# Conditional token mixing and gated feed-forward with ternary octonion-structured weights

A Trainium2 kernel in raw Bass, and a series of changes to it. Each change is traced through the code, then its result is given.

The kernel walks the token rows in NT tiles of 256, each handled as two sub-tiles of 128 rows. SP moves weights, inputs, residuals and outputs; the tensor engine forms the mixing, gate, up and down products in PSUM. ACT applies Silu and writes the high fp16 parts, DVE writes the low parts and combines the products, and Pool builds sums of `h_f` chunks (the rounds `k`) and part of the outputs. The work is software-pipelined: while the chunks of one tile are computed, the previous tile's `h_f` is split, its down product is formed as they end, and the last tile is written out separately. Counting semaphores such as `z_lo_ready`, `wd_ready`, `o_ready` and `residual_loaded` order the engines, several of them starting above zero.

## The inputs

The reference program's inputs, by name, type and shape:

~~~text
x: float32 [32, 64, 1024]
itok_B_0_15: int32 [32]
L0_cond_weights: float32 [16, 64, 64]
L0_ffn_w_gate: float32 [8, 341, 128]
L0_ffn_w_up: float32 [8, 341, 128]
L0_ffn_w_down: float32 [8, 128, 341]
~~~

## The kernel

This version passes the check below. Parts that the changes do not touch are left out, as marked.

~~~python
from contextlib import ExitStack
import concourse.bass as bass
from concourse import mybir
ALU = mybir.AluOpType
ACT = mybir.ActivationFunctionType
F32 = mybir.dt.float32
F16 = mybir.dt.float16
I32 = mybir.dt.int32
AX = mybir.AxisListType
P = 128
TOK = 256
SUB = TOK // P
TRIPLES = [(1, 2, 3), (1, 4, 5), (1, 7, 6), (2, 4, 6), (2, 5, 7), (3, 4, 7), (3, 6, 5)]
GAM = (1, -1, 1, 1)
TAU = (-1, 1, -1, -1)
G2 = (-1, 1)
T2 = (-1, 1)
def octonion_signs():
    s = {(0, 0): 1}
    for i in range(1, 8):
        s[0, i] = 1
        s[i, 0] = 1
# ... lines 23 to 28 left out
RHO = (1, 1, 1, 1, 1, 1, 1, -1)
KAPPA = (1, 1, 1, -1, 1, 1, 1, 1)
F_SIGN = {(0, 0): (1, 1, -1, 1), (0, 1): (1, -1, -1, -1), (1, 0): (-1, 1, 1, -1), (1, 1): (1, 1, -1, -1)}
def parity(n):
    return -1 if bin(n).count("1") % 2 else 1
def weight(*terms):
    return tuple(sorted(terms))
def plan():
    e = octonion_signs()
    part, q, pr, r = {}, {}, {}, {}
    for K in range(4):
        for p in range(4):
            a, b, c, d = e[K][p], e[K][p + 4], e[K + 4][p], e[K + 4][p + 4]
            A = K ^ p
            B = A + 4
            if GAM[K] * a * d == TAU[p]:
                part[K, p] = (A, a)
                r[0, K, p] = (weight((B, b), (A, -a * TAU[p])), p + 4)
                r[1, K, p] = (weight((B, c), (A, -a * GAM[K])), p)
            else:
                part[K, p] = (B, b * TAU[p])
                r[0, K, p] = (weight((A, a), (B, -b * TAU[p])), p)
                r[1, K, p] = (weight((A, d), (B, -b * GAM[K])), p + 4)
    for a in range(2):
        for b in range(2):
            X, Y = part[2 * a, 2 * b], part[2 * a, 2 * b + 1]
            Z, W = part[2 * a + 1, 2 * b], part[2 * a + 1, 2 * b + 1]
            if X[0] == W[0] and G2[a] * X[1] * W[1] == T2[b]:
                q[a, b] = weight(X)
                pr[2 * a, b] = (weight(Y, (X[0], -T2[b] * X[1])), 2 * b + 1)
                pr[2 * a + 1, b] = (weight(Z, (X[0], -G2[a] * X[1])), 2 * b)
            else:
                q[a, b] = weight((Y[0], T2[b] * Y[1]))
                pr[2 * a, b] = (weight(X, (Y[0], -T2[b] * Y[1])), 2 * b)
                pr[2 * a + 1, b] = (weight(W, (Y[0], -G2[a] * Y[1])), 2 * b + 1)
    for K in range(4):
        for h in range(2):
            total = {}
            def add(w, f, i):
                for j, s in w:
                    total[j, i] = total.get((j, i), 0) + s * f
            def add_s(w, f, p):
                add(w, f, p)
                add(w, f * TAU[p], p + 4)
            f = GAM[K] if h else 1
            g = G2[K // 2] if K % 2 else 1
            for b in range(2):
                add_s(q[K // 2, b], f * g, 2 * b)
                add_s(q[K // 2, b], f * g * T2[b], 2 * b + 1)
                add_s(pr[K, b][0], f, pr[K, b][1])
            for p in range(4):
                add(*(r[h, K, p][0], 1, r[h, K, p][1]))
            k = K + 4 * h
            assert {x: v for x, v in total.items() if v} == {(i ^ k, i): e[k][i] for i in range(8)}
    return q, pr, r
def down_plan():
    e = octonion_signs()
    corr = {}
    for h in range(2):
        for v in range(2):
            for K in range(4):
                for p in range(4):
                    j = K ^ p
                    given = RHO[K + 4 * h] * KAPPA[p + 4 * v] * F_SIGN[h, v][j] * sum(
                        parity(K & r) * parity(j & r) * parity(p & r) for r in range(4)) // 4
                    if given != e[K + 4 * h][p + 4 * v]:
                        assert (h, v, p) not in corr
                        corr[h, v, p] = (K, weight((j + 4 * (h ^ v), 8 * e[K + 4 * h][p + 4 * v])))
            assert sorted(corr[h, v, p][0] for p in range(4)) == [0, 1, 2, 3]
    return corr
def build(nc, x, cond, cond_w, w_gate, w_up, w_down, out):
    NB, C, D = x.shape
    H8, D8 = w_gate.shape[1], w_gate.shape[2]
    NT = NB * C // TOK
    BPT = TOK // C
    assert D8 == P and D == 8 * P and 2 * C == P and w_down.shape == (8, P, H8)
    WIN = [0, P, H8 - P]
    DUP = 2 * P - WIN[2]
    NQ = len(WIN)
    CHUNKS = [(K, w) for w in range(NQ) for K in range(4)]
    NC = len(CHUNKS)
    NU = NC // 2
    NR = 2 * NQ
    NOP = 14
    HALF = D // 2
    TOP = float(2 ** 12)
    Y_AFTER = {2: 0, 4: 1, 6: 2, 8: 3}
    Y_AFTER_FIRST = {6: 0, 7: 1, 8: 2, 9: 3}
    TURN_AFTER = {1: 0, 3: 1, 5: 2}
    Y_MAX_AFTER, Y_CHAIN_AFTER = 9, 10
    BACK_AFTER = (5, 7)
    G_AFTER = 9
    POOL_SLOTS = (5, 7)
    Y_PIECES = [slice(8, 14), slice(0, 4), slice(4, 8)]
    wq, wpr, wr = plan()
    corr = down_plan()
    slots = {weight((j, 1)): j for j in range(8)}
    for w in [*wq.values(), *(v[0] for v in wpr.values()), *(v[0] for v in wr.values())]:
        slots.setdefault(w, len(slots))
    NSLOT = len(slots)
    xr = x.rearrange("b c t -> (b c) t")
    outr = out.rearrange("b c t -> (b c) t")
    with ExitStack() as ctx:
        def sb(name, shape, dt):
            return ctx.enter_context(nc.sbuf_tensor(name, shape, dt))
        def sem(name):
            return ctx.enter_context(nc.semaphore(name))
# ... lines 136 to 159 left out
        ps = ctx.enter_context(nc.psum_tensor("ps", [P, 8, 512], F32))
# ... lines 161 to 174 left out
        def col(n, w=1):
            return small[:, n:n + w]
# ... lines 177 to 185 left out
        Q_BANK, Y_BANK = 6, 7
        def bank_r(s, m):
            return ps[:, 3 * s + m, :].rearrange("p (h t) -> p h t", h=2)
        def bank_pr(s):
            return ps[:, 3 * s + 2, :].rearrange("p (m t) -> p m t", m=2)
        bank_q = ps[:, Q_BANK, :].rearrange("p (m t) -> p m t", m=2)
        def bank_y(T, r):
            n = [Y_BANK, 0, 1, 2][r] if isinstance(T, int) and T == 0 else Y_BANK
            return ps[:, n, :].rearrange("p (i t) -> p i t", i=2)
        total = ps[:, Q_BANK, 0:1]
        def bank_t(n):
            return ps[:, n, :].bitcast(F16).rearrange("p (j d) -> p j d", j=8)
        def down_banks(s):
            return {"c0": ps[:, 3 * s, :].rearrange("p (k o) -> p k o", k=4),
                    "c1": ps[:, 3 * s + 1, :].rearrange("p (k o) -> p k o", k=4),
                    "u0": ps[:, 3 * s + 2, :].rearrange("p (r h o) -> p r h o", r=2, h=2),
                    "u1": ps[:, Q_BANK + s, :].rearrange("p (r h o) -> p r h o", r=2, h=2)}
        gate_loaded = [sem(f"gate_loaded_{w}") for w in range(NQ)]
        up_loaded = sem("up_loaded")
        down_loaded = sem("down_loaded")
        idx_loaded = sem("idx_loaded")
        cond_loaded = sem("cond_loaded")
        x_loaded = sem("x_loaded")
        residual_loaded = sem("residual_loaded")
        out_stored = sem("out_stored")
        ones_set = sem("ones_set")
        ident_set = sem("ident_set")
# ... lines 213 to 253 left out
        z_ready = sem("z_ready")
        z_ready_last = sem("z_ready_last")
        pairs_ready_last = sem("pairs_ready_last")
        z_hi_ready = sem("z_hi_ready")
        z_lo_ready = sem("z_lo_ready")
        parts_read = sem("parts_read")
        last_c_done = sem("last_c_done")
        last_u1_done = sem("last_u1_done")
        down_done = sem("down_done")
        ud_ready = sem("ud_ready")
        wd_ready = sem("wd_ready")
        c_added = sem("c_added")
        w_added = sem("w_added")
        o_ready = sem("o_ready")
        def round_buffer(T, k):
            if isinstance(T, int) and T == NT - 1 and k > 0:
                return x_in[:, k - 1].rearrange("p (r t) -> p r t", r=4) if k < 3 else y_f[:, 4 * k - 12:4 * k - 8]
            return z_f[:]
        def pair_up(eng, add, pairs, k):
            w, v = divmod(k, 2)
            for r0 in range(2):
                signs = [KAPPA[2 * a + 1 + 4 * v] * parity(r0) for a in range(2)]
                a_runs = [(slice(0, 2), signs[0])] if signs[0] == signs[1] else [
                    (slice(a, a + 1), signs[a]) for a in range(2)]
                for a, sign in a_runs:
                    c = 4 * w + 2 * a.start
                    n = a.stop - a.start
                    op = add(pairs[:, a, r0, :], h_f[:, c:c + 2 * n - 1:2, v, :],
                             h_f[:, c + 1:c + 2 * n:2, v, :], sign)
            return op
        def finish_round(add, dst, pairs):
            add(dst[:, 0:2], pairs[:, 0], pairs[:, 1], 1)
            return add(dst[:, 2:4], pairs[:, 0], pairs[:, 1], -1)
        def later(T):
            return not isinstance(T, int) or T > 0
        easy = [w for w, n in slots.items() if n >= 8 and len(w) == 2 and w[0][1] > 0]
        by_pool = [easy[-n:] for n in POOL_SLOTS]
        DVE_SLOTS = [NSLOT - 8 - n for n in POOL_SLOTS]
        g_blocks = []
        for (h, v), f in F_SIGN.items():
            for r in range(4):
                r1, r0 = divmod(r, 2)
                terms = [(4 * (h ^ v) + 2 * a + (r0 ^ (f[2 * a] != f[2 * a + 1])), f[2 * a] * (1, parity(r1))[a])
                         for a in range(2)]
                g_blocks.append((down_u[:, :, v, r, h, :], tuple(terms)))
        g_of_dve = [b for b in g_blocks if b[1][0][1] < 0 and b[1][1][1] < 0]
        g_of_pool = [b for b in g_blocks if b not in g_of_dve]
        def back_to_outputs(eng, T, s, r0, halves=range(2)):
            n = SUB * T + s
            if r0 == 0:
                eng.wait_ge(c_added, n + SUB + 1)
                eng.wait_ge(wd_ready, n + SUB + 1)
            o = o_sb[:, s, :].rearrange("p (h a b o) -> p h a b o", h=2, a=2, b=2)
            for h in halves:
                for k0 in range(2):
                    signs = [RHO[4 * h + 2 * k1 + k0] * parity(k0 & r0) for k1 in range(2)]
                    k1_runs = [(slice(0, 2), signs[0])] if signs[0] == signs[1] else [
                        (slice(k1, k1 + 1), signs[k1]) for k1 in range(2)]
                    for k1, sign in k1_runs:
                        dst = o[:, h, k1, k0, :]
                        last = eng.tensor_tensor(dst, dst, wd_sb[:, k1, r0, h, :],
                                                 ALU.add if sign > 0 else ALU.subtract)
            return last
        block = ctx.enter_context(nc.Block())
        @block.sync
        def _(sp):
            def load_x(T):
                if later(T):
                    sp.wait_ge(y_done, 4 * T)
                sp.dma_start(x_in[:], xr[bass.ds(T * TOK, TOK), :].rearrange("(s p) t -> p s t", p=P)
                             ).then_inc(x_loaded, 16)
            def load_cond(T):
                for b in range(BPT):
                    h = b % 2
                    which = sp.value_load(idx_sb[0:1, bass.ds(T * BPT + b, 1)], min_val=0,
                                          max_val=cond_w.shape[0] - 1)
                    sp.dma_start(cond_bd[C * h:C * h + C, b // 2, C * h:C * h + C],
                                 cond_w[bass.ds(which, 1), :, :].rearrange("a c d -> (a c) d")
                                 ).then_inc(cond_loaded, 16)
            def load_residual(T):
                if later(T):
                    sp.wait_ge(out_stored, 16 * SUB * T)
                sp.dma_start(o_sb[:], xr[bass.ds(T * TOK, TOK), :].rearrange("(s p) t -> p s t", p=P)
                             ).then_inc(residual_loaded, 16)
            def store(T, s):
                sp.wait_ge(o_ready, SUB * T + s + 2)
                sp.dma_start(outr[bass.ds(T * TOK + s * P, P), :], o_sb[:, s, :]).then_inc(out_stored, 16)
            sp.dma_start(idx_sb[:], cond.rearrange("(a b) -> a b", a=1)).then_inc(idx_loaded, 16)
            for w in range(NQ):
                sp.dma_start(raw[0][:, w], w_gate[:, WIN[w]:WIN[w] + P, :].rearrange("j o d -> o j d")
                             ).then_inc(gate_loaded[w], 16)
            load_x(0)
            sp.wait_ge(idx_loaded, 16)
            sp.wait_ge(cond_zeroed, 1)
            load_cond(0)
            for w in range(NQ):
                sp.dma_start(raw[1][:, w], w_up[:, WIN[w]:WIN[w] + P, :].rearrange("j o d -> o j d")
                             ).then_inc(up_loaded, 16)
            sp.dma_start(raw_down, w_down.rearrange("j o d -> o j d")).then_inc(down_loaded, 16)
            load_x(1)
            load_cond(1)
            sp.wait_ge(transposed, 3 * NQ)
            load_residual(0)
            load_x(2)
            load_cond(2)
            store(0, 0)
            with sp.Fori(2, NT - 1) as T:
                load_x(T + 1)
                load_cond(T + 1)
                store(T - 2, 1)
                load_residual(T - 1)
                store(T - 1, 0)
            store(NT - 3, 1)
            load_residual(NT - 2)
            for s in range(SUB):
                store(NT - 2, s)
                sp.wait_ge(out_stored, 16 * (SUB * (NT - 2) + s + 1))
                sp.dma_start(o_sb[:, s, :], xr[bass.ds((NT - 1) * TOK + s * P, P), :]
                             ).then_inc(residual_loaded, 16)
            store(NT - 1, 0)
            for h in range(2):
                sp.wait_ge(o_ready, SUB * NT + h + 1)
                sp.dma_start(outr[bass.ds((NT - 1) * TOK + P, P), h * HALF:(h + 1) * HALF],
                             o_sb[:, 1, h * HALF:(h + 1) * HALF]).then_inc(out_stored, 16)
            sp.wait_ge(out_stored, 16 * (SUB * NT + 1))
        @block.gpsimd
        def _(pool):
            pool.memset(ones[:], 1.0).then_inc(ones_set, 1)
            pool.memset(ones_w2[:], 1.0).then_inc(ones_set, 1)
            pool.memset(ident[:], 0.0).then_inc(ones_set, 1)
# ... lines 384 to 388 left out
            def signed_add(dst, a, b, sign):
                return pool.tensor_tensor(dst, a, b, ALU.add if sign > 0 else ALU.subtract)
            def all_max(T, own_ready, own, everyone, done):
                pool.wait_ge(own_ready, T + 1)
                pool.sem_inc(reduce_due, 1)
                pool.partition_all_reduce(everyone, own, P, bass.bass_isa.ReduceOp.max).then_inc(done, 1)
            def all_max_h(T):
                all_max(T, h_max1_ready, h_max1, h_all, h_all_ready)
            def all_max_y(T):
                all_max(T, y_max_ready, y_max, y_all, y_all_ready)
# ... lines 399 to 410 left out
            def pairs(T, k):
                pool.wait_ge(h_ready, NC * T + 4 * (k // 2) + 4)
                pool.wait_ge(z_ready, NR * T + k + 1)
                pair_up(pool, signed_add, h_pairs, k).then_inc(pairs_ready, 1)
            def finish(T, k):
                pool.wait_ge(pairs_ready, NR * T + k + 1)
                pool.wait_ge(z_lo_ready, NR * T + k + 1)
                finish_round(signed_add, round_buffer(T, k), h_pairs).then_inc(z_ready, 1)
            def even_round_of_last_tile(k):
                T, i = NT - 1, k // 2
                if k == 0:
                    pool.wait_ge(y_done, 4 * NT)
                    pool.wait_ge(y_ready, 3 * NT)
                    pool.wait_ge(z_lo_ready, NR * T + 1)
                pool.wait_ge(z_ready, NR * T + i + 1)
                pair_up(pool, signed_add, h_pairs, k).then_inc(pairs_ready, 1)
                pool.wait_ge(pairs_ready, NR * T + i + 1)
                finish_round(signed_add, round_buffer(T, k), h_pairs).then_inc(z_ready, 1)
            def back(T, s):
                back_to_outputs(pool, T, s, 0).then_inc(w_added, 1)
                pool.wait_ge(w_added, SUB * T + s + 1)
                back_to_outputs(pool, T, s, 1).then_inc(o_ready, 1)
            def first_rounds(T):
                pairs(T, 0)
                finish(T, 0)
                pairs(T, 1)
            def other_rounds(T):
                for k in range(1, NR):
                    finish(T, k)
                    if k + 1 < NR:
                        pairs(T, k + 1)
            def add_terms(dst, get, w):
                (ja, sa), (jb, sb_) = w
                return signed_add(dst, get(ja), get(jb), sb_) if sa > 0 else signed_add(dst, get(jb), get(ja), -1)
            def build_slots(m):
                t = table[m]
                pool.wait_ge(turned, NQ * (m + 1))
                for w in by_pool[m]:
                    add_terms(t[:, slots[w]], lambda j: t[:, j], w).then_inc(slots_by_pool, 1)
            def down_weights():
# ... lines 451 to 453 left out
                for r0 in range(2):
                    signed_add(down_pairs[:, :, r0::2, :], down_t[:, :, 0::2, :], down_t[:, :, 1::2, :],
                               parity(r0)).then_inc(down_paired, 1)
                pool.wait_ge(down_paired, 2)
                for dst, w in g_of_pool:
# ... lines 459 to 471 left out
                sum_y(T + 1)
                all_max_y(T + 1)
                all_max_h(T)
                first_rounds(T)
            other_rounds(NT - 2)
            all_max_h(NT - 1)
            even_round_of_last_tile(0)
            even_round_of_last_tile(2)
            back(NT - 2, 0)
            even_round_of_last_tile(4)
            back(NT - 2, 1)
        @block.scalar
        def _(act):
            def copy_y(T, r):
                act.wait_ge(y_done, 4 * T + r + 1)
                if later(T):
                    act.wait_ge(y_ready, 3 * T)
                act.activation(y_f[:, 2 * r:2 * r + 2, :], bank_y(T, r), ACT.Copy).then_inc(y_copied, 1)
            def y_hi(T, pieces=range(len(Y_PIECES))):
                act.wait_ge(y_chain, 4 * T + 4)
                act.wait_ge(y_summed, 5 * T + 5)
                if later(T):
                    act.wait_ge(products, 3 * NC * T)
                for ops in (Y_PIECES[i] for i in pieces):
                    act.activation(y_op[:, ops, 0, :], y_f[:, ops], ACT.Copy, scale=y_up
                                   ).then_inc(y_hi_ready, 1)
            def h_hi(T, c):
                if c == 0:
                    act.wait_ge(h_chain, 4 * (T + 1))
                    if not (isinstance(T, int) and T == NT - 1):
                        act.wait_ge(down_done, SUB * (T + 1))
                act.activation(h_op[:, c, :, 0, :], h_f[:, c], ACT.Copy, scale=h_up).then_inc(h_hi_ready, 1)
            def z_hi(T, k):
                if not (isinstance(T, int) and T == NT - 1):
                    act.wait_ge(z_ready, NR * T + k + 2)
                elif k % 2 == 0:
                    act.wait_ge(z_ready, NR * T + k // 2 + 2)
                else:
                    act.wait_ge(z_ready_last, k // 2 + 1)
                act.activation(z_op[:, k, 0], round_buffer(T, k), ACT.Copy, scale=h_up).then_inc(z_hi_ready, 1)
            def chunk(T, c):
                n, u = NC * T + c, NU * T + c // 2
                if c % 2 == 0:
                    act.wait_ge(q_done, u + 1)
                    if later(T) or c > 0:
                        act.wait_ge(p_ready, n)
                    act.activation(q_sb[:], bank_q, ACT.Copy).then_inc(q_copied, 1)
                if later(T):
                    h_hi(T - 1, c)
                    if c % 2 == 0:
                        z_hi(T - 1, c // 2)
                if c == 0:
                    act.wait_ge(ffn_scales_set, 2 * (T + 1))
                if c == NC - 1 and not later(T):
                    y_hi(1, range(1))
                act.wait_ge(g_ready, n + 1)
                act.activation(g_sb[:, c % 2], g_sb[:, c % 2], ACT.Silu, scale=gate_scale
                               ).then_inc(silu_ready, 1)
            def copy_down(T, sub_tiles=range(SUB)):
                for s in sub_tiles:
# ... lines 532 to 535 left out
                    act.wait_ge(down_scale_ready, T + 1)
                    act.wait_ge(wd_ready, SUB * T + s + SUB)
                    act.activation(ud_sb[:], down_banks(s)["u1"], ACT.Copy, scale=down_scale
                                   ).then_inc(ud_ready, 1)
            def turned_out(n, dst, w):
                act.wait_ge(transposed, n + 1)
                act.activation(dst, bank_t(w), ACT.Copy).then_inc(turned, 1)
            def sum_abs(n, src, size, dst):
                if n > 0:
                    act.wait_ge(abs_summed, n)
                act.activation(junk[:, 0:size], src, ACT.Abs, accum_out=dst).then_inc(abs_summed, 1)
            act.sem_inc(ud_ready, SUB)
            act.wait_ge(ones_set, 1)
            act.activation(warm, ones[:, 0:1], ACT.Silu)
            for w in range(NQ):
                act.wait_ge(gate_loaded[w], 16)
                sum_abs(w, raw[0][:, w].rearrange("p j d -> p (j d)"), 8 * P, abs_sum[0][:, w:w + 1])
            for r in range(4):
                copy_y(0, r)
            act.wait_ge(up_loaded, 16 * NQ)
            for w in range(NQ):
                sum_abs(NQ + w, raw[1][:, w].rearrange("p j d -> p (j d)"), 8 * P, abs_sum[1][:, w:w + 1])
            for w in range(NQ):
                turned_out(w, table[0][:, 0:8, w, :], 3 + w)
            act.wait_ge(down_loaded, 16)
            sum_abs(2 * NQ, raw_down.rearrange("p j d -> p (j d)"), 8 * H8, abs_sum[2])
            for w in range(NQ):
                turned_out(NQ + w, table[1][:, 0:8, w, :], w)
            y_hi(0)
            for c in range(NC):
                chunk(0, c)
                if c in TURN_AFTER:
# ... lines 568 to 580 left out
            y_hi(1, range(1, len(Y_PIECES)))
            act.wait_ge(down_c_ready, len(corr))
            act.wait_ge(down_g_ready, len(g_of_pool))
            act.wait_ge(down_g_ready_dve, len(g_of_dve))
            with act.Fori(1, NT - 1) as T:
                for c in range(NC):
# ... lines 587 to 605 left out
        def _(dve):
            counts = (8 * H8 * P,) * 3
            def signed_add(dst, a, b, sign):
                return dve.tensor_tensor(dst, a, b, ALU.add if sign > 0 else ALU.subtract)
            def scales(m):
                dve.wait_ge(total_ready, m + 1)
                for dst, f in ((scale[m], 1.0), (half[m], 0.5), (minus_half[m], -0.5)):
                    dve.tensor_scalar(dst, total, f / counts[m], None, ALU.mult).then_inc(scale_ready, 1)
            def ternary(m, dst, src, part=0):
                dve.wait_ge(scale_ready, 3 * (m + 1))
                dve.tensor_scalar(dst, src, minus_half[m], None, ALU.is_lt).then_inc(compared, 1)
                dve.wait_ge(compared, m + part + 1)
                dve.scalar_tensor_tensor(out=dst, in0=src, scalar=half[m], in1=dst, op0=ALU.is_gt,
                                         op1=ALU.subtract).then_inc(tern_ready, 1)
# ... lines 620 to 629 left out
            def build_table(m):
                t = table[m]
                dve.wait_ge(turned, NQ * (m + 1))
                for w, s in slots.items():
                    if s >= 8 and w not in by_pool[m]:
                        combine(t[:, s], lambda j: t[:, j], w).then_inc(slots_built, 1)
            def y_scale(T):
                dve.wait_ge(y_copied, 4 * T + 4)
                dve.tensor_reduce(y_max, y_f[:, 0:8, :], AX.XY, ALU.max, apply_absolute_value=True
                                  ).then_inc(y_max_ready, 1)
# ... lines 640 to 649 left out
            def y_power(T):
                power_of_two(T, y_all_ready, y_all, y_pow, y_down, y_up, y_chain)
            def h_power(T):
                power_of_two(T, h_all_ready, h_all, h_pow, h_down, h_up, h_chain)
                dve.wait_ge(h_chain, 4 * T + 4)
            def ffn_scales(T):
                dve.wait_ge(y_chain, 4 * T + 4)
                if later(T):
                    dve.wait_ge(h_ready, NC * T)
                dve.tensor_scalar(gate_scale, y_down, scale[0], None, ALU.mult).then_inc(ffn_scales_set, 1)
                dve.tensor_scalar(up_scale, y_down, scale[1], None, ALU.mult).then_inc(ffn_scales_set, 1)
            def y_lo(T, pieces):
                dve.wait_ge(y_chain, 4 * T + 4)
                for i in pieces:
                    ops = Y_PIECES[i]
                    dve.wait_ge(y_hi_ready, 3 * T + i + 1)
                    dve.scalar_tensor_tensor(out=y_op[:, ops, 1, :], in0=y_f[:, ops], scalar=y_up,
                                             in1=y_op[:, ops, 0, :], op0=ALU.mult, op1=ALU.subtract
                                             ).then_inc(y_ready, 1)
            def lo_part(dst, src, hi):
                return dve.scalar_tensor_tensor(out=dst, in0=src, scalar=h_up, in1=hi, op0=ALU.mult,
                                                op1=ALU.subtract)
            def h_lo(T, c):
                dve.wait_ge(h_hi_ready, NC * T + c + 1)
                lo_part(h_op[:, c, :, 1, :], h_f[:, c], h_op[:, c, :, 0, :]).then_inc(h_lo_ready, 1)
            def z_lo(T, k):
                dve.wait_ge(z_hi_ready, NR * T + k + 1)
                lo_part(z_op[:, k, 1], round_buffer(T, k), z_op[:, k, 0]).then_inc(z_lo_ready, 1)
            def split_h(w):
                for c in range(4 * w, 4 * w + 4):
                    h_lo(NT - 1, c)
            def split_z(w):
                for k in range(2 * w, 2 * w + 2):
                    z_lo(NT - 1, k)
            def split_window(w):
                split_h(w)
                split_z(w)
            def odd_round_of_last_tile(k):
                i = k // 2
                if i == 0:
                    dve.wait_ge(h_ready, NC * NT)
                    dve.wait_ge(y_done, 4 * NT)
                    dve.wait_ge(y_ready, 3 * NT)
                else:
                    dve.wait_ge(z_ready_last, i)
                pair_up(dve, signed_add, g_sb, k).then_inc(pairs_ready_last, 1)
                dve.wait_ge(pairs_ready_last, i + 1)
                finish_round(signed_add, round_buffer(NT - 1, k), g_sb).then_inc(z_ready_last, 1)
            def add_p(dst, bank, m, K):
                pm = p_sb[:, m:m + 1, :]
                if GAM[K] > 0:
                    return dve.tensor_tensor(dst, bank, pm.broadcast_to([P, 2, TOK]), ALU.add)
                signed_add(dst[:, 0], bank[:, 0], p_sb[:, m], 1)
                return signed_add(dst[:, 1], bank[:, 1], p_sb[:, m], -1)
            def chunk(T, c, with_max):
                n, u = NC * T + c, NU * T + c // 2
                K, s = CHUNKS[c][0], c % 2
                dve.wait_ge(q_copied, u + 1)
                dve.wait_ge(products, 3 * n + 1)
                if c > 0 or later(T):
                    dve.wait_ge(u_ready, n)
                signed_add(p_sb[:], bank_pr(s), q_sb[:], G2[K // 2] if K % 2 else 1).then_inc(p_ready, 1)
                if later(T):
                    h_lo(T - 1, c)
                dve.wait_ge(p_ready, n + 1)
                dve.wait_ge(products, 3 * n + 2)
                if c >= 2 or later(T):
                    dve.wait_ge(h_ready, n - 1)
                add_p(g_sb[:, s], bank_r(s, 0), 0, K).then_inc(g_ready, 1)
                dve.wait_ge(products, 3 * n + 3)
                if c > 0 or later(T):
                    dve.wait_ge(h_ready, n)
                add_p(u_sb[:], bank_r(s, 1), 1, K).then_inc(u_ready, 1)
                if later(T):
                    if c % 2 == 0:
                        z_lo(T - 1, c // 2)
                    dve.wait_ge(h_lo_ready, n - NC + 1)
                    dve.wait_ge(pairs_ready, NR * (T - 1) + 2 * (c // 4) + 2)
                if c == NC - 1 and not later(T):
                    y_lo(1, range(1))
                dve.wait_ge(silu_ready, n + 1)
                dve.wait_ge(u_ready, n + 1)
                dve.scalar_tensor_tensor(out=h_f[:, c], in0=u_sb[:], scalar=up_scale, in1=g_sb[:, s],
                                         op0=ALU.mult, op1=ALU.mult).then_inc(h_ready, 1)
                if with_max:
                    dve.wait_ge(h_ready, n + 1)
                    dve.tensor_reduce(h_max[:, c:c + 1], h_f[:, c], AX.XY, ALU.max, apply_absolute_value=True
                                      ).then_inc(h_max_ready, 1)
            def h_max_of_chunks(tiles):
                dve.wait_ge(h_max_ready, NC * tiles)
                dve.tensor_reduce(h_max1, h_max, AX.X, ALU.max).then_inc(h_max1_ready, 1)
            def h_max_of_tile(T):
                dve.wait_ge(h_ready, NC * (T + 1))
                dve.tensor_reduce(h_max1, h_f[:], AX.XYZ, ALU.max, apply_absolute_value=True
                                  ).then_inc(h_max1_ready, 1)
            def set_down_scale(T):
                if later(T):
                    dve.wait_ge(wd_ready, SUB * (T + 1))
                dve.tensor_scalar(down_scale, h_down, scale[2], 0.25, ALU.mult, ALU.mult).then_inc(down_scale_ready, 1)
            def add_down(T, s):
                n = SUB * T + s
                banks = down_banks(s)
                if s == 0:
                    dve.wait_ge(residual_loaded, 16 * (T + 1))
                    dve.wait_ge(down_scale_ready, T + 1)
                elif isinstance(T, int) and T == NT - 1:
                    dve.wait_ge(residual_loaded, 16 * (T + 2))
                the_last = isinstance(T, int) and (T, s) == (NT - 1, SUB - 1)
                if the_last:
                    dve.wait_ge(last_c_done, 1)
                else:
                    dve.wait_ge(down_done, n + SUB + 1)
                o = o_sb[:, s, :].rearrange("p (h k o) -> p h k o", h=2, k=4)
                for h in range(2):
                    last = dve.scalar_tensor_tensor(out=o[:, h], in0=banks[f"c{h}"], scalar=down_scale,
                                                    in1=o[:, h], op0=ALU.mult, op1=ALU.add)
                last.then_inc(c_added, 1)
                if the_last:
                    dve.wait_ge(down_done, n + SUB + 1)
                dve.wait_ge(ud_ready, n + SUB + 1)
                dve.wait_ge(o_ready, n + 1)
                for k1 in range(2):
                    last = dve.scalar_tensor_tensor(out=wd_sb[:, k1], in0=banks["u0"], scalar=down_scale,
                                                    in1=ud_sb[:], op0=ALU.mult,
                                                    op1=ALU.subtract if k1 else ALU.add)
                last.then_inc(wd_ready, 1)
            dve.sem_inc(wd_ready, SUB)
            dve.sem_inc(c_added, SUB)
            dve.sem_inc(z_lo_ready, 1)
            dve.sem_inc(o_ready, 1)
            scales(0)
            ternary(0, tern[0], raw[0])
# ... lines 782 to 808 left out
            set_down_scale(0)
            def back(T, s, r0):
                if r0 == 1:
                    dve.wait_ge(w_added, SUB * T + s + 1)
                back_to_outputs(dve, T, s, r0).then_inc(o_ready if r0 else w_added, 1)
            def tile(T):
                for c in range(NC):
# ... lines 816 to 826 left out
                add_down(T - 1, 0)
                for r0 in range(2):
                    back(T - 1, 0, r0)
                add_down(T - 1, 1)
                set_down_scale(T)
            tile(1)
            with dve.Fori(2, NT - 1) as T:
                tile(T)
            for c in range(NC):
                chunk(NT - 1, c, with_max=True)
                if c in BACK_AFTER:
                    back(NT - 3, SUB - 1, BACK_AFTER.index(c))
            h_max_of_chunks(2)
            odd_round_of_last_tile(1)
            h_power(NT - 1)
            odd_round_of_last_tile(3)
            add_down(NT - 2, 0)
            split_window(0)
            odd_round_of_last_tile(5)
            split_window(1)
            split_h(2)
            add_down(NT - 2, 1)
            set_down_scale(NT - 1)
            split_z(2)
            add_down(NT - 1, 0)
            for r0 in range(2):
                back(NT - 1, 0, r0)
            add_down(NT - 1, 1)
            for h in range(2):
                back_to_outputs(dve, NT - 1, 1, 0, range(h, h + 1)).then_inc(w_added, 1)
                dve.wait_ge(w_added, SUB * NT + h)
                back_to_outputs(dve, NT - 1, 1, 1, range(h, h + 1)).then_inc(o_ready, 1)
        @block.tensor
        def _(pe):
            def sum_abs(m):
                pe.wait_ge(abs_summed, min(3 * m + 3, 7))
                if m < 2:
                    for w in range(NQ):
                        mm = pe.matmul(total, (ones_w2 if w == NQ - 1 else ones)[:], abs_sum[m][:, w:w + 1],
                                       start=(w == 0), stop=(w == NQ - 1))
                else:
                    mm = pe.matmul(total, ones[:], abs_sum[m], start=True, stop=True)
                mm.then_inc(total_ready, 1)
            def turn(m, w, bank):
                pe.wait_ge(tern_ready, m + 1 if m < 2 else 3 + w)
                for j in range(8):
                    src = tern[m][:, w, j, :] if m < 2 else tern_down[:, j, WIN[w]:WIN[w] + P]
                    mm = pe.transpose(bank_t(bank)[:, j, :], src, ident[:])
                mm.then_inc(transposed, 1)
# ... lines 876 to 887 left out
            def group(dst, m, terms):
                for i, (slot, q, op) in enumerate(terms):
                    for e in range(2):
                        mm = pe.matmul(dst, table[m][:, slot, q, :], y_op[:, op, e, :],
                                       start=(i == 0 and e == 0), stop=(i == len(terms) - 1 and e == 1))
                return mm
            def gate_up(T, c):
# ... lines 895 to 898 left out
                if c % 2 == 0:
# ... lines 900 to 903 left out
                    for m in range(2):
                        if m == 1 and c == 0 and not later(T):
                            pe.wait_ge(slots_built, sum(DVE_SLOTS))
                            pe.wait_ge(slots_by_pool, sum(POOL_SLOTS))
                        mm = group(bank_q[:, m], m, [(slots[wq[K // 2, b]], q, 12 + b) for b in range(2)])
                    mm.then_inc(q_done, 1)
                if c >= 2 or later(T):
                    pe.wait_ge(p_ready, n - 1)
                if c < 2 and later(T):
                    pe.wait_ge(wd_ready, SUB * (T - 1) + c + 1)
                for m in range(2):
                    mm = group(bank_pr(s)[:, m], m, [(slots[wpr[K, b][0]], q, 8 + wpr[K, b][1]) for b in range(2)])
# ... lines 916 to 920 left out
                for m in range(2):
                    if c >= 2 or later(T):
                        pe.wait_ge(u_ready if m else g_ready, n - 1)
                    for h in range(2):
                        mm = group(bank_r(s, m)[:, h], m, [(slots[wr[h, K, p][0]], q, wr[h, K, p][1])
# ... lines 926 to 942 left out
            window_ends = [i for i, x in enumerate(products_of_down) if i + 1 == len(products_of_down)
                           or products_of_down[i + 1][0] // 2 > x[0] // 2]
            def down(T):
                done = NC * (T + 2) if not isinstance(T, int) else NC * min(T + 2, NT)
                T_int = T if isinstance(T, int) else None
                for s in range(SUB):
                    ordered = by_bank if (T_int, s) == (NT - 1, SUB - 1) else products_of_down
                    first = {bank: next(i for i, x in enumerate(ordered) if x[2] == bank)
                             for bank in ("c0", "c1", "u0", "u1")}
                    last = {x[2]: i for i, x in enumerate(ordered)}
                    banks = down_banks(s)
                    pe.wait_ge(u_ready, done - 1 + s)
                    if isinstance(T, int) and T == NT - 1:
                        pe.wait_ge(wd_ready, SUB * T + s + 1)
                        pe.wait_ge(ud_ready, SUB * T + s + 1)
                        pe.wait_ge(c_added, SUB * T + s + 1)
                    got = None
                    for i, (k, is_z, bank, place, operand, w) in enumerate(ordered):
                        if s == 0 and (k, is_z) != got:
                            got = (k, is_z)
                            if is_z:
                                pe.wait_ge(z_lo_ready, NR * T + k + 2)
                            else:
                                pe.wait_ge(h_lo_ready, NC * T + 2 * k + 2)
                        mm = pe.matmul(banks[bank][:, place], operand[:, P * s:P * s + P], w,
                                       start=(i == first[bank]), stop=(i == last[bank]), skip_group_check=True)
                        if T_int == NT - 2 and s == SUB - 1 and i in window_ends[:-1]:
                            mm.then_inc(parts_read, 1)
                        if ordered is by_bank and i == last["c1"]:
                            mm.then_inc(last_c_done, 1)
                        if ordered is by_bank and i == last["u1"]:
                            mm.then_inc(last_u1_done, 1)
                    mm.then_inc(down_done, 1)
# ... lines 976 to 991 left out
            pe.wait_ge(slots_built, DVE_SLOTS[0])
            pe.wait_ge(slots_by_pool, POOL_SLOTS[0])
            pe.wait_ge(scale_ready, 9)
            for c in range(NC):
# ... lines 996 to 1001 left out
                if c in Y_AFTER_FIRST:
                    pe.wait_ge(turned, 3 * NQ)
                    y_round(1, Y_AFTER_FIRST[c])
            pe.wait_ge(down_c_ready, len(corr))
            pe.wait_ge(down_g_ready, len(g_of_pool))
            pe.wait_ge(down_g_ready_dve, len(g_of_dve))
            with pe.Fori(1, NT - 1) as T:
                for c in range(NC):
# ... lines 1010 to 1020 left out
_INS = ["x", "itok_B_0_15", "L0_cond_weights", "L0_ffn_w_gate", "L0_ffn_w_up", "L0_ffn_w_down"]
def kernel(**inputs):
# ... lines 1023 to 1028 left out
    for name in _INS:
        a = _np.ascontiguousarray(inputs[name])
        arrays[f"in_{name}_dram"] = a
        args.append(nc.dram_tensor(f"in_{name}_dram", a.shape, _mybir.dt.from_np(a.dtype), kind="ExternalInput").ap())
    args.append(nc.dram_tensor("out_dram", inputs["x"].shape, F32, kind="ExternalOutput").ap())
# ... lines 1034 to 1037 left out
~~~

## The check

Each version is built for the chip and then run in the instruction-level simulator with its race detector on. The run must end, and the outputs must be finite and agree with the reference within bounds. A version can fail by a data race (a PSUM bank conflict among them), a semaphore race, a deadlock, NaN or inf, wrong values, a read of memory that it has not written, or a refusal by the build. The simulator fills memory that was never written with NaN and refuses most reads of bytes that still belong to an earlier tile.

## Change 1, to the kernel above

~~~diff
--- before.py
+++ after.py
@@ -201,7 +201,7 @@
                     "u0": ps[:, 3 * s + 2, :].rearrange("p (r h o) -> p r h o", r=2, h=2),
                     "u1": ps[:, Q_BANK + s, :].rearrange("p (r h o) -> p r h o", r=2, h=2)}
         gate_loaded = [sem(f"gate_loaded_{w}") for w in range(NQ)]
-        up_loaded = sem("up_loaded")
+        up_loaded = [sem(f"up_loaded_{w}") for w in range(NQ)]
         down_loaded = sem("down_loaded")
         idx_loaded = sem("idx_loaded")
         cond_loaded = sem("cond_loaded")
@@ -265,6 +265,10 @@
         c_added = sem("c_added")
         w_added = sem("w_added")
         o_ready = sem("o_ready")
+        def rows_of(T):
+            if isinstance(T, int) and T == NT - 1:
+                return h_f_flat[:, 0:SUB * D].rearrange("p (s t) -> p s t", s=SUB)
+            return o_sb[:]
         def round_buffer(T, k):
             if isinstance(T, int) and T == NT - 1 and k > 0:
                 return x_in[:, k - 1].rearrange("p (r t) -> p r t", r=4) if k < 3 else y_f[:, 4 * k - 12:4 * k - 8]
@@ -303,7 +307,7 @@
             if r0 == 0:
                 eng.wait_ge(c_added, n + SUB + 1)
                 eng.wait_ge(wd_ready, n + SUB + 1)
-            o = o_sb[:, s, :].rearrange("p (h a b o) -> p h a b o", h=2, a=2, b=2)
+            o = rows_of(T)[:, s, :].rearrange("p (h a b o) -> p h a b o", h=2, a=2, b=2)
             for h in halves:
                 for k0 in range(2):
                     signs = [RHO[4 * h + 2 * k1 + k0] * parity(k0 & r0) for k1 in range(2)]
@@ -331,13 +335,16 @@
                                  cond_w[bass.ds(which, 1), :, :].rearrange("a c d -> (a c) d")
                                  ).then_inc(cond_loaded, 16)
             def load_residual(T):
-                if later(T):
+                if isinstance(T, int) and T == NT - 1:
+                    sp.wait_ge(h_lo_ready, NC * T + 4)
+                    sp.wait_ge(z_lo_ready, NR * T + 3)
+                elif later(T):
                     sp.wait_ge(out_stored, 16 * SUB * T)
-                sp.dma_start(o_sb[:], xr[bass.ds(T * TOK, TOK), :].rearrange("(s p) t -> p s t", p=P)
+                sp.dma_start(rows_of(T), xr[bass.ds(T * TOK, TOK), :].rearrange("(s p) t -> p s t", p=P)
                              ).then_inc(residual_loaded, 16)
             def store(T, s):
                 sp.wait_ge(o_ready, SUB * T + s + 2)
-                sp.dma_start(outr[bass.ds(T * TOK + s * P, P), :], o_sb[:, s, :]).then_inc(out_stored, 16)
+                sp.dma_start(outr[bass.ds(T * TOK + s * P, P), :], rows_of(T)[:, s, :]).then_inc(out_stored, 16)
             sp.dma_start(idx_sb[:], cond.rearrange("(a b) -> a b", a=1)).then_inc(idx_loaded, 16)
             for w in range(NQ):
                 sp.dma_start(raw[0][:, w], w_gate[:, WIN[w]:WIN[w] + P, :].rearrange("j o d -> o j d")
@@ -348,7 +355,7 @@
             load_cond(0)
             for w in range(NQ):
                 sp.dma_start(raw[1][:, w], w_up[:, WIN[w]:WIN[w] + P, :].rearrange("j o d -> o j d")
-                             ).then_inc(up_loaded, 16)
+                             ).then_inc(up_loaded[w], 16)
             sp.dma_start(raw_down, w_down.rearrange("j o d -> o j d")).then_inc(down_loaded, 16)
             load_x(1)
             load_cond(1)
@@ -365,16 +372,14 @@
                 store(T - 1, 0)
             store(NT - 3, 1)
             load_residual(NT - 2)
-            for s in range(SUB):
-                store(NT - 2, s)
-                sp.wait_ge(out_stored, 16 * (SUB * (NT - 2) + s + 1))
-                sp.dma_start(o_sb[:, s, :], xr[bass.ds((NT - 1) * TOK + s * P, P), :]
-                             ).then_inc(residual_loaded, 16)
+            load_residual(NT - 1)
+            store(NT - 2, 0)
+            store(NT - 2, 1)
             store(NT - 1, 0)
             for h in range(2):
                 sp.wait_ge(o_ready, SUB * NT + h + 1)
                 sp.dma_start(outr[bass.ds((NT - 1) * TOK + P, P), h * HALF:(h + 1) * HALF],
-                             o_sb[:, 1, h * HALF:(h + 1) * HALF]).then_inc(out_stored, 16)
+                             rows_of(NT - 1)[:, 1, h * HALF:(h + 1) * HALF]).then_inc(out_stored, 16)
             sp.wait_ge(out_stored, 16 * (SUB * NT + 1))
         @block.gpsimd
         def _(pool):
@@ -550,11 +555,16 @@
             for w in range(NQ):
                 act.wait_ge(gate_loaded[w], 16)
                 sum_abs(w, raw[0][:, w].rearrange("p j d -> p (j d)"), 8 * P, abs_sum[0][:, w:w + 1])
-            for r in range(4):
-                copy_y(0, r)
-            act.wait_ge(up_loaded, 16 * NQ)
-            for w in range(NQ):
+            def sum_abs_up(w):
+                act.wait_ge(up_loaded[w], 16)
                 sum_abs(NQ + w, raw[1][:, w].rearrange("p j d -> p (j d)"), 8 * P, abs_sum[1][:, w:w + 1])
+            copy_y(0, 0)
+            copy_y(0, 1)
+            copy_y(0, 2)
+            sum_abs_up(0)
+            copy_y(0, 3)
+            sum_abs_up(1)
+            sum_abs_up(2)
             for w in range(NQ):
                 turned_out(w, table[0][:, 0:8, w, :], 3 + w)
             act.wait_ge(down_loaded, 16)
@@ -759,7 +769,7 @@
                     dve.wait_ge(last_c_done, 1)
                 else:
                     dve.wait_ge(down_done, n + SUB + 1)
-                o = o_sb[:, s, :].rearrange("p (h k o) -> p h k o", h=2, k=4)
+                o = rows_of(T)[:, s, :].rearrange("p (h k o) -> p h k o", h=2, k=4)
                 for h in range(2):
                     last = dve.scalar_tensor_tensor(out=o[:, h], in0=banks[f"c{h}"], scalar=down_scale,
                                                     in1=o[:, h], op0=ALU.mult, op1=ALU.add)
@@ -845,9 +855,9 @@
             odd_round_of_last_tile(5)
             split_window(1)
             split_h(2)
+            split_z(2)
             add_down(NT - 2, 1)
             set_down_scale(NT - 1)
-            split_z(2)
             add_down(NT - 1, 0)
             for r0 in range(2):
                 back(NT - 1, 0, r0)
~~~

The last tile's residual moves from `o_sb` into `h_f_flat` as one load, up-weight sums get a semaphore per window, and `split_z(2)` runs before `add_down(NT - 2, 1)`. Two things are to be checked: whether all reads of the `h_f` chunks under `rows_of(NT - 1)` precede `load_residual(NT - 1)`, and whether `residual_loaded` reaches every count that `add_down` awaits.

`rows_of(NT - 1)` spans `SUB * D` = 2048 values of `h_f_flat`. A chunk holds 2 x 256 = 512, so these are chunks 0 to 3, read by `h_hi`, `h_lo`, the maxima in `chunk`, and `pair_up` of rounds 0 and 1. The fourth `h_lo`, behind its `h_hi`, brings `h_lo_ready` to `NC * T + 4`. `z_lo_ready` starts at 1 and reaches `NR * T + 3` with round 1's `z_lo`, after both rounds have finished; `h_max_of_chunks` has awaited the maxima. The reads come first.

`residual_loaded` rises by 16 per `load_residual`. SP calls it once per tile, NT times, for 16 * NT, which `add_down(NT - 1, 0)` awaits. `add_down(NT - 1, 1)` still executes `dve.wait_ge(residual_loaded, 16 * (T + 2))`, that is 16 * (NT + 1).

DVE stops there. `o_ready` began at 1 and has counted 2 * NT - 1 sub-tiles, so it stands at 2 * NT. SP's first half-row store awaits `SUB * NT + h + 1` = 2 * NT + 1, which only the `back_to_outputs` behind DVE's wait supplies. No load follows on SP, so neither engine moves.

Verdict: it deadlocks.

Result: the version deadlocked.

~~~text
DeadlockException: Deadlock detected!
simulate(): machine quiescent with 5 timeline(s) still parked — deadlock:
  The program has branches, so an instruction said to be still to come may never run.
  Core 0: DVE is stuck at I-2707 (EventSemaphore, just before kernel.py:774): residual_loaded (Sem110) is 128 and must be >= 144. Everything found on this core that adds to it has run; SP I-376 (DMACopy, kernel.py:343) is the last in program order.
  Core 0: PL is stuck at I-5667 (EventSemaphore, just after kernel.py:318): barrier_Pool_Activation_PE_DVE_SP_gather (Sem96) is 2 and must be >= 4. SP I-5664 (Drain, just after kernel.py:381) would add 1, but comes 3 instructions after I-384, where SP is stuck; 1 more instruction would add to it.
[cut]
~~~

## Change 2, to the kernel above

~~~diff
--- before.py
+++ after.py
@@ -201,7 +201,7 @@
                     "u0": ps[:, 3 * s + 2, :].rearrange("p (r h o) -> p r h o", r=2, h=2),
                     "u1": ps[:, Q_BANK + s, :].rearrange("p (r h o) -> p r h o", r=2, h=2)}
         gate_loaded = [sem(f"gate_loaded_{w}") for w in range(NQ)]
-        up_loaded = sem("up_loaded")
+        up_loaded = [sem(f"up_loaded_{w}") for w in range(NQ)]
         down_loaded = sem("down_loaded")
         idx_loaded = sem("idx_loaded")
         cond_loaded = sem("cond_loaded")
@@ -265,6 +265,10 @@
         c_added = sem("c_added")
         w_added = sem("w_added")
         o_ready = sem("o_ready")
+        def rows_of(T):
+            if isinstance(T, int) and T == NT - 1:
+                return h_f_flat[:, 0:SUB * D].rearrange("p (s t) -> p s t", s=SUB)
+            return o_sb[:]
         def round_buffer(T, k):
             if isinstance(T, int) and T == NT - 1 and k > 0:
                 return x_in[:, k - 1].rearrange("p (r t) -> p r t", r=4) if k < 3 else y_f[:, 4 * k - 12:4 * k - 8]
@@ -303,7 +307,7 @@
             if r0 == 0:
                 eng.wait_ge(c_added, n + SUB + 1)
                 eng.wait_ge(wd_ready, n + SUB + 1)
-            o = o_sb[:, s, :].rearrange("p (h a b o) -> p h a b o", h=2, a=2, b=2)
+            o = rows_of(T)[:, s, :].rearrange("p (h a b o) -> p h a b o", h=2, a=2, b=2)
             for h in halves:
                 for k0 in range(2):
                     signs = [RHO[4 * h + 2 * k1 + k0] * parity(k0 & r0) for k1 in range(2)]
@@ -331,13 +335,16 @@
                                  cond_w[bass.ds(which, 1), :, :].rearrange("a c d -> (a c) d")
                                  ).then_inc(cond_loaded, 16)
             def load_residual(T):
-                if later(T):
+                if isinstance(T, int) and T == NT - 1:
+                    sp.wait_ge(h_lo_ready, NC * T + 4)
+                    sp.wait_ge(z_lo_ready, NR * T + 3)
+                elif later(T):
                     sp.wait_ge(out_stored, 16 * SUB * T)
-                sp.dma_start(o_sb[:], xr[bass.ds(T * TOK, TOK), :].rearrange("(s p) t -> p s t", p=P)
+                sp.dma_start(rows_of(T), xr[bass.ds(T * TOK, TOK), :].rearrange("(s p) t -> p s t", p=P)
                              ).then_inc(residual_loaded, 16)
             def store(T, s):
                 sp.wait_ge(o_ready, SUB * T + s + 2)
-                sp.dma_start(outr[bass.ds(T * TOK + s * P, P), :], o_sb[:, s, :]).then_inc(out_stored, 16)
+                sp.dma_start(outr[bass.ds(T * TOK + s * P, P), :], rows_of(T)[:, s, :]).then_inc(out_stored, 16)
             sp.dma_start(idx_sb[:], cond.rearrange("(a b) -> a b", a=1)).then_inc(idx_loaded, 16)
             for w in range(NQ):
                 sp.dma_start(raw[0][:, w], w_gate[:, WIN[w]:WIN[w] + P, :].rearrange("j o d -> o j d")
@@ -348,7 +355,7 @@
             load_cond(0)
             for w in range(NQ):
                 sp.dma_start(raw[1][:, w], w_up[:, WIN[w]:WIN[w] + P, :].rearrange("j o d -> o j d")
-                             ).then_inc(up_loaded, 16)
+                             ).then_inc(up_loaded[w], 16)
             sp.dma_start(raw_down, w_down.rearrange("j o d -> o j d")).then_inc(down_loaded, 16)
             load_x(1)
             load_cond(1)
@@ -365,16 +372,14 @@
                 store(T - 1, 0)
             store(NT - 3, 1)
             load_residual(NT - 2)
-            for s in range(SUB):
-                store(NT - 2, s)
-                sp.wait_ge(out_stored, 16 * (SUB * (NT - 2) + s + 1))
-                sp.dma_start(o_sb[:, s, :], xr[bass.ds((NT - 1) * TOK + s * P, P), :]
-                             ).then_inc(residual_loaded, 16)
+            load_residual(NT - 1)
+            store(NT - 2, 0)
+            store(NT - 2, 1)
             store(NT - 1, 0)
             for h in range(2):
                 sp.wait_ge(o_ready, SUB * NT + h + 1)
                 sp.dma_start(outr[bass.ds((NT - 1) * TOK + P, P), h * HALF:(h + 1) * HALF],
-                             o_sb[:, 1, h * HALF:(h + 1) * HALF]).then_inc(out_stored, 16)
+                             rows_of(NT - 1)[:, 1, h * HALF:(h + 1) * HALF]).then_inc(out_stored, 16)
             sp.wait_ge(out_stored, 16 * (SUB * NT + 1))
         @block.gpsimd
         def _(pool):
@@ -550,11 +555,16 @@
             for w in range(NQ):
                 act.wait_ge(gate_loaded[w], 16)
                 sum_abs(w, raw[0][:, w].rearrange("p j d -> p (j d)"), 8 * P, abs_sum[0][:, w:w + 1])
-            for r in range(4):
-                copy_y(0, r)
-            act.wait_ge(up_loaded, 16 * NQ)
-            for w in range(NQ):
+            def sum_abs_up(w):
+                act.wait_ge(up_loaded[w], 16)
                 sum_abs(NQ + w, raw[1][:, w].rearrange("p j d -> p (j d)"), 8 * P, abs_sum[1][:, w:w + 1])
+            copy_y(0, 0)
+            copy_y(0, 1)
+            copy_y(0, 2)
+            sum_abs_up(0)
+            copy_y(0, 3)
+            sum_abs_up(1)
+            sum_abs_up(2)
             for w in range(NQ):
                 turned_out(w, table[0][:, 0:8, w, :], 3 + w)
             act.wait_ge(down_loaded, 16)
@@ -752,14 +762,12 @@
                 if s == 0:
                     dve.wait_ge(residual_loaded, 16 * (T + 1))
                     dve.wait_ge(down_scale_ready, T + 1)
-                elif isinstance(T, int) and T == NT - 1:
-                    dve.wait_ge(residual_loaded, 16 * (T + 2))
                 the_last = isinstance(T, int) and (T, s) == (NT - 1, SUB - 1)
                 if the_last:
                     dve.wait_ge(last_c_done, 1)
                 else:
                     dve.wait_ge(down_done, n + SUB + 1)
-                o = o_sb[:, s, :].rearrange("p (h k o) -> p h k o", h=2, k=4)
+                o = rows_of(T)[:, s, :].rearrange("p (h k o) -> p h k o", h=2, k=4)
                 for h in range(2):
                     last = dve.scalar_tensor_tensor(out=o[:, h], in0=banks[f"c{h}"], scalar=down_scale,
                                                     in1=o[:, h], op0=ALU.mult, op1=ALU.add)
@@ -845,9 +853,9 @@
             odd_round_of_last_tile(5)
             split_window(1)
             split_h(2)
+            split_z(2)
             add_down(NT - 2, 1)
             set_down_scale(NT - 1)
-            split_z(2)
             add_down(NT - 1, 0)
             for r0 in range(2):
                 back(NT - 1, 0, r0)
~~~

The last tile's residual moves into `h_f_flat` as one load with one wait in `add_down`, up-weight loads get separate semaphores, and `split_z(2)` moves earlier. Two things are to be checked: whether `h_lo_ready` and `z_lo_ready` in `load_residual` cover every reader of the `h_f` chunks it overwrites, and whether `split_z(2)` can finish without anything that `add_down(NT - 2, 1)` releases.

A chunk of `h_f` is 2 x 256 values, so `h_f_flat[:, 0:SUB * D]` is chunks 0 to 3. ACT reads them in `h_hi`, DVE in `h_lo`, the maxima and round 1, Pool in round 0; rounds 2 to 5 use chunks 4 to 11. The fourth `h_lo` sets `h_lo_ready` to `NC * T + 4` after its `h_hi`. `z_lo_ready` starts at 1 and gets to `NR * T + 3` after `z_hi` of rounds 0 and 1, each awaiting its `finish_round`. `h_max_of_chunks` has awaited the maxima, so every reader is covered.

`split_z(2)` needs `z_hi` of rounds 4 and 5. Round 5 ran earlier on DVE. Round 4 on Pool stands behind `back(NT - 2, 0)`, which needs `c_added` and `wd_ready` at 2 * (NT - 2) + 3, both from `add_down(NT - 2, 0)`. `copy_down(NT - 2)` asks no more of `wd_ready`. Pool's `back(NT - 2, 1)` comes after round 4, so nothing of `add_down(NT - 2, 1)` is needed.

NT loads give `residual_loaded` 16 * NT, and `add_down(NT - 1, 0)` awaits that for both sub-tiles.

Verdict: it passes the check.

Result: the version passed the check.

## Change 3, on top of change 2

This one passes the check and is taken as given; later changes start from it.

~~~diff
--- before.py
+++ after.py
@@ -117,8 +117,10 @@
     TURN_AFTER = {1: 0, 3: 1, 5: 2}
     Y_MAX_AFTER, Y_CHAIN_AFTER = 9, 10
     BACK_AFTER = (5, 7)
+    LAST_OF_DVE = (1, 3)
+    LAST_OF_POOL = tuple(k for k in range(NR) if k not in LAST_OF_DVE)
     G_AFTER = 9
-    POOL_SLOTS = (5, 7)
+    POOL_SLOTS = (6, 8)
     Y_PIECES = [slice(8, 14), slice(0, 4), slice(4, 8)]
     wq, wpr, wr = plan()
     corr = down_plan()
@@ -269,6 +271,10 @@
             if isinstance(T, int) and T == NT - 1:
                 return h_f_flat[:, 0:SUB * D].rearrange("p (s t) -> p s t", s=SUB)
             return o_sb[:]
+        def wd_of(T, s):
+            if isinstance(T, int) and (T, s) == (NT - 2, SUB - 1):
+                return g_sb[:].rearrange("p a r (h o) -> p a r h o", h=2)
+            return wd_sb[:]
         def round_buffer(T, k):
             if isinstance(T, int) and T == NT - 1 and k > 0:
                 return x_in[:, k - 1].rearrange("p (r t) -> p r t", r=4) if k < 3 else y_f[:, 4 * k - 12:4 * k - 8]
@@ -315,7 +321,7 @@
                         (slice(k1, k1 + 1), signs[k1]) for k1 in range(2)]
                     for k1, sign in k1_runs:
                         dst = o[:, h, k1, k0, :]
-                        last = eng.tensor_tensor(dst, dst, wd_sb[:, k1, r0, h, :],
+                        last = eng.tensor_tensor(dst, dst, wd_of(T, s)[:, k1, r0, h, :],
                                                  ALU.add if sign > 0 else ALU.subtract)
             return last
         block = ctx.enter_context(nc.Block())
@@ -421,8 +427,8 @@
                 pool.wait_ge(pairs_ready, NR * T + k + 1)
                 pool.wait_ge(z_lo_ready, NR * T + k + 1)
                 finish_round(signed_add, round_buffer(T, k), h_pairs).then_inc(z_ready, 1)
-            def even_round_of_last_tile(k):
-                T, i = NT - 1, k // 2
+            def round_of_last_tile(k):
+                T, i = NT - 1, LAST_OF_POOL.index(k)
                 if k == 0:
                     pool.wait_ge(y_done, 4 * NT)
                     pool.wait_ge(y_ready, 3 * NT)
@@ -480,11 +486,9 @@
                 first_rounds(T)
             other_rounds(NT - 2)
             all_max_h(NT - 1)
-            even_round_of_last_tile(0)
-            even_round_of_last_tile(2)
+            for k in LAST_OF_POOL:
+                round_of_last_tile(k)
             back(NT - 2, 0)
-            even_round_of_last_tile(4)
-            back(NT - 2, 1)
         @block.scalar
         def _(act):
             def copy_y(T, r):
@@ -509,10 +513,10 @@
             def z_hi(T, k):
                 if not (isinstance(T, int) and T == NT - 1):
                     act.wait_ge(z_ready, NR * T + k + 2)
-                elif k % 2 == 0:
-                    act.wait_ge(z_ready, NR * T + k // 2 + 2)
+                elif k in LAST_OF_POOL:
+                    act.wait_ge(z_ready, NR * T + LAST_OF_POOL.index(k) + 2)
                 else:
-                    act.wait_ge(z_ready_last, k // 2 + 1)
+                    act.wait_ge(z_ready_last, LAST_OF_DVE.index(k) + 1)
                 act.activation(z_op[:, k, 0], round_buffer(T, k), ACT.Copy, scale=h_up).then_inc(z_hi_ready, 1)
             def chunk(T, c):
                 n, u = NC * T + c, NU * T + c // 2
@@ -694,8 +698,8 @@
             def split_window(w):
                 split_h(w)
                 split_z(w)
-            def odd_round_of_last_tile(k):
-                i = k // 2
+            def round_of_last_tile(k):
+                i = LAST_OF_DVE.index(k)
                 if i == 0:
                     dve.wait_ge(h_ready, NC * NT)
                     dve.wait_ge(y_done, 4 * NT)
@@ -775,9 +779,12 @@
                 if the_last:
                     dve.wait_ge(down_done, n + SUB + 1)
                 dve.wait_ge(ud_ready, n + SUB + 1)
-                dve.wait_ge(o_ready, n + 1)
+                if isinstance(T, int) and (T, s) == (NT - 2, SUB - 1):
+                    dve.wait_ge(z_ready_last, len(LAST_OF_DVE))
+                else:
+                    dve.wait_ge(o_ready, n + 1)
                 for k1 in range(2):
-                    last = dve.scalar_tensor_tensor(out=wd_sb[:, k1], in0=banks["u0"], scalar=down_scale,
+                    last = dve.scalar_tensor_tensor(out=wd_of(T, s)[:, k1], in0=banks["u0"], scalar=down_scale,
                                                     in1=ud_sb[:], op0=ALU.mult,
                                                     op1=ALU.subtract if k1 else ALU.add)
                 last.then_inc(wd_ready, 1)
@@ -845,17 +852,19 @@
                 if c in BACK_AFTER:
                     back(NT - 3, SUB - 1, BACK_AFTER.index(c))
             h_max_of_chunks(2)
-            odd_round_of_last_tile(1)
+            round_of_last_tile(1)
             h_power(NT - 1)
-            odd_round_of_last_tile(3)
+            round_of_last_tile(3)
             add_down(NT - 2, 0)
             split_window(0)
-            odd_round_of_last_tile(5)
             split_window(1)
             split_h(2)
             split_z(2)
             add_down(NT - 2, 1)
             set_down_scale(NT - 1)
+            dve.wait_ge(o_ready, SUB * (NT - 2) + 2)
+            for r0 in range(2):
+                back(NT - 2, 1, r0)
             add_down(NT - 1, 0)
             for r0 in range(2):
                 back(NT - 1, 0, r0)
@@ -961,7 +970,8 @@
                     banks = down_banks(s)
                     pe.wait_ge(u_ready, done - 1 + s)
                     if isinstance(T, int) and T == NT - 1:
-                        pe.wait_ge(wd_ready, SUB * T + s + 1)
+                        if ordered is products_of_down:
+                            pe.wait_ge(wd_ready, SUB * T + s + 1)
                         pe.wait_ge(ud_ready, SUB * T + s + 1)
                         pe.wait_ge(c_added, SUB * T + s + 1)
                     got = None
@@ -972,6 +982,8 @@
                                 pe.wait_ge(z_lo_ready, NR * T + k + 2)
                             else:
                                 pe.wait_ge(h_lo_ready, NC * T + 2 * k + 2)
+                        if ordered is by_bank and i == last["c1"] + 1:
+                            pe.wait_ge(wd_ready, SUB * T + s + 1)
                         mm = pe.matmul(banks[bank][:, place], operand[:, P * s:P * s + P], w,
                                        start=(i == first[bank]), stop=(i == last[bank]), skip_group_check=True)
                         if T_int == NT - 2 and s == SUB - 1 and i in window_ends[:-1]:
~~~

## Change 4, on top of change 3

~~~diff
--- before.py
+++ after.py
@@ -120,7 +120,7 @@
     LAST_OF_DVE = (1, 3)
     LAST_OF_POOL = tuple(k for k in range(NR) if k not in LAST_OF_DVE)
     G_AFTER = 9
-    POOL_SLOTS = (6, 8)
+    POOL_SLOTS = (5, 7)
     Y_PIECES = [slice(8, 14), slice(0, 4), slice(4, 8)]
     wq, wpr, wr = plan()
     corr = down_plan()
@@ -271,10 +271,6 @@
             if isinstance(T, int) and T == NT - 1:
                 return h_f_flat[:, 0:SUB * D].rearrange("p (s t) -> p s t", s=SUB)
             return o_sb[:]
-        def wd_of(T, s):
-            if isinstance(T, int) and (T, s) == (NT - 2, SUB - 1):
-                return g_sb[:].rearrange("p a r (h o) -> p a r h o", h=2)
-            return wd_sb[:]
         def round_buffer(T, k):
             if isinstance(T, int) and T == NT - 1 and k > 0:
                 return x_in[:, k - 1].rearrange("p (r t) -> p r t", r=4) if k < 3 else y_f[:, 4 * k - 12:4 * k - 8]
@@ -321,7 +317,7 @@
                         (slice(k1, k1 + 1), signs[k1]) for k1 in range(2)]
                     for k1, sign in k1_runs:
                         dst = o[:, h, k1, k0, :]
-                        last = eng.tensor_tensor(dst, dst, wd_of(T, s)[:, k1, r0, h, :],
+                        last = eng.tensor_tensor(dst, dst, wd_sb[:, k1, r0, h, :],
                                                  ALU.add if sign > 0 else ALU.subtract)
             return last
         block = ctx.enter_context(nc.Block())
@@ -779,12 +775,9 @@
                 if the_last:
                     dve.wait_ge(down_done, n + SUB + 1)
                 dve.wait_ge(ud_ready, n + SUB + 1)
-                if isinstance(T, int) and (T, s) == (NT - 2, SUB - 1):
-                    dve.wait_ge(z_ready_last, len(LAST_OF_DVE))
-                else:
-                    dve.wait_ge(o_ready, n + 1)
+                dve.wait_ge(o_ready, n + 1)
                 for k1 in range(2):
-                    last = dve.scalar_tensor_tensor(out=wd_of(T, s)[:, k1], in0=banks["u0"], scalar=down_scale,
+                    last = dve.scalar_tensor_tensor(out=wd_sb[:, k1], in0=banks["u0"], scalar=down_scale,
                                                     in1=ud_sb[:], op0=ALU.mult,
                                                     op1=ALU.subtract if k1 else ALU.add)
                 last.then_inc(wd_ready, 1)
@@ -862,7 +855,6 @@
             split_z(2)
             add_down(NT - 2, 1)
             set_down_scale(NT - 1)
-            dve.wait_ge(o_ready, SUB * (NT - 2) + 2)
             for r0 in range(2):
                 back(NT - 2, 1, r0)
             add_down(NT - 1, 0)
@@ -970,8 +962,7 @@
                     banks = down_banks(s)
                     pe.wait_ge(u_ready, done - 1 + s)
                     if isinstance(T, int) and T == NT - 1:
-                        if ordered is products_of_down:
-                            pe.wait_ge(wd_ready, SUB * T + s + 1)
+                        pe.wait_ge(wd_ready, SUB * T + s + 1)
                         pe.wait_ge(ud_ready, SUB * T + s + 1)
                         pe.wait_ge(c_added, SUB * T + s + 1)
                     got = None
@@ -982,8 +973,6 @@
                                 pe.wait_ge(z_lo_ready, NR * T + k + 2)
                             else:
                                 pe.wait_ge(h_lo_ready, NC * T + 2 * k + 2)
-                        if ordered is by_bank and i == last["c1"] + 1:
-                            pe.wait_ge(wd_ready, SUB * T + s + 1)
                         mm = pe.matmul(banks[bank][:, place], operand[:, P * s:P * s + P], w,
                                        start=(i == first[bank]), stop=(i == last[bank]), skip_group_check=True)
                         if T_int == NT - 2 and s == SUB - 1 and i in window_ends[:-1]:
~~~

The change drops `wd_of` so that all tiles use `wd_sb`, restores `POOL_SLOTS` and the early `wd_ready` wait, and removes an `o_ready` wait before `back(NT - 2, 1)`. Two things are to be checked: whether the `o_ready` wait in `add_down(NT - 2, 1)` orders it and `back(NT - 2, 1)` after Pool's `back(NT - 2, 0)`, and whether no circular wait forms through `wd_ready`.

In `add_down(NT - 2, 1)`, `n` is 2 * (NT - 2) + 1, so `dve.wait_ge(o_ready, n + 1)` asks for 2 * (NT - 2) + 2, the count of the removed wait. From its start of 1, `o_ready` gets there only with the second pass of Pool's `back(NT - 2, 0)`. Pool's reads of `wd_sb` and its wait on `w_added` are then over. `back(NT - 2, 1)` follows on DVE, so its `w_added` increment comes after that wait. `add_down(NT - 1, 0)` overwrites `wd_sb` only at the next `o_ready` count, from `back(NT - 2, 1)`.

Pool's `back(NT - 2, 0)` needs `wd_ready` at 2 * (NT - 2) + 3, which `add_down(NT - 2, 0)` gives before any split of the last tile. Pool's rounds 0, 2, 4 and 5 await `z_lo_ready` only at `NR * T + 1`, the previous tile's last count, and precede that `back`. They raise `z_ready` to the counts that `z_hi` of rounds 4 and 5 awaits, so `split_z(2)` completes first. The restored tensor-engine wait for sub-tile 1 asks for 2 * NT, supplied by `add_down(NT - 2, 1)`, which awaits no last-tile product. No circle closes.

Verdict: it passes the check.

Result: the version passed the check.
